# A change to a kernel

A Trainium2 kernel in Tile for eight cores. Each change is traced through the code before it is run; then its result is given, and at the end why.

## The inputs

From the reference program:

~~~python
kernel_name = 'mk_seq_preln_d1_jaxref_r8_c805de'
~~~

The reference program's inputs, by name, type and shape, before any split over the cores:

~~~text
L0_attn_x: bfloat16 [8, 512, 128]
L0_attn_ln0_g: bfloat16 [128]
L0_attn_ln0_b: bfloat16 [128]
L0_attn_ln1_g: bfloat16 [128]
L0_attn_ln1_b: bfloat16 [128]
L0_attn_time_decay: bfloat16 [128]
L0_attn_time_first: bfloat16 [128]
L0_attn_tm_k: bfloat16 [128]
L0_attn_tm_v: bfloat16 [128]
L0_attn_tm_r: bfloat16 [128]
L0_attn_Wk: bfloat16 [128, 128]
L0_attn_Wv: bfloat16 [128, 128]
L0_attn_Wr: bfloat16 [128, 128]
L0_attn_Wo: bfloat16 [128, 128]
L0_attn_cm_k: bfloat16 [128]
L0_attn_cm_r: bfloat16 [128]
L0_attn_Wck: bfloat16 [128, 512]
L0_attn_Wcv: bfloat16 [512, 128]
L0_attn_Wcr: bfloat16 [128, 128]
L0_ffn_ln1_g: bfloat16 [128]
L0_ffn_ln1_b: bfloat16 [128]
L0_ffn_ln2_g: bfloat16 [128]
L0_ffn_ln2_b: bfloat16 [128]
L0_ffn_Wq: bfloat16 [128, 128]
L0_ffn_Wk: bfloat16 [128, 128]
L0_ffn_Wv: bfloat16 [128, 128]
L0_ffn_Wo: bfloat16 [128, 128]
L0_ffn_Wg: bfloat16 [128, 8]
L0_ffn_W1: bfloat16 [8, 128, 512]
L0_ffn_b1: bfloat16 [8, 512]
L0_ffn_W2: bfloat16 [8, 512, 128]
L0_ffn_b2: bfloat16 [8, 128]
~~~

## The kernel

This version passes the check below. Lines that stand in the diff are not repeated here, as marked.

~~~python
import concourse.bass as bass
import concourse.tile as tile
from concourse import mybir
from concourse.masks import make_identity
from concourse.libnrt import PhysicalAddress, get_dma_mask_from_physical, logical_to_physical_core_id
F32 = mybir.dt.float32
BF = mybir.dt.bfloat16
HF = mybir.dt.float16
ACT = mybir.ActivationFunctionType
ALU = mybir.AluOpType
T, C, FF, E, H = 512, 128, 512, 8, 16
EPS = 1e-5
SHIFT = 40.0
def input_shard_spec():
    return {"L0_attn_x": (("core_a", "core_b", "hbm"), None, None)}
def kernel(tc, ins, outs):
    nc = tc.nc
    V, S, G, P = nc.vector, nc.scalar, nc.gpsimd, nc.tensor
    A = lambda n: ins["L0_attn_" + n]
    Fn = lambda n: ins["L0_ffn_" + n]
    out = outs[0]
    with tc.sbuf_pool(name="w", bufs=1) as wp, tc.sbuf_pool(name="a", bufs=1) as ap:
        def wt(shape, dt=BF, name=None):
            return wp.tile(shape, dt, name=name)
        def at(shape, dt=BF, name=None):
            return ap.tile(shape, dt, name=name)
        S.preload_act_table_set("natural_log_exp_and_others")
        xtok = at([128, 4, 128], BF, "xtok")
        names = [("a", "ln0_g"), ("a", "ln0_b"), ("a", "tm_k"), ("a", "tm_v"), ("a", "tm_r"),
                 ("a", "time_decay"), ("a", "time_first")]
        names2 = [("a", "ln1_g"), ("a", "ln1_b"), ("a", "cm_k"), ("a", "cm_r"),
                  ("f", "ln1_g"), ("f", "ln1_b"), ("f", "ln2_g"), ("f", "ln2_b")]
        NV, NV2 = len(names), len(names2)
# ... lines 34 to 40 stand in the diff
        make_identity(nc, ident[:])
        def load(name, src, shape, eng):
            t = wt(shape, BF, name)
            eng.dma_start(out=t[:], in_=src)
            return t
        wk = load("wk", A("Wk")[:], [128, 128], nc.scalar)
        wv = load("wv", A("Wv")[:], [128, 128], nc.sync)
        wr = load("wr", A("Wr")[:], [128, 128], nc.sync)
        wo = load("wo", A("Wo")[:], [128, 128], G)
        for i in range(NV2):
            (nc.sync if i % 2 else G).dma_start(out=vrow2[i:i + 1, :], in_=src[names2[i]][:].unsqueeze(0))
        wck = load("wck", A("Wck")[:], [128, 512], nc.sync)
        wcr = load("wcr", A("Wcr")[:], [128, 128], G)
        wcv = load("wcv", A("Wcv")[:].rearrange("(c p) d -> p c d", p=128), [128, 4, 128], nc.sync)
        fq = load("fq", Fn("Wq")[:], [128, 128], nc.sync)
        fk = load("fk", Fn("Wk")[:], [128, 128], nc.sync)
        fv = load("fv", Fn("Wv")[:], [128, 128], nc.sync)
        fo = load("fo", Fn("Wo")[:], [128, 128], nc.sync)
        fg = load("fg", Fn("Wg")[:], [128, 8], nc.sync)
        b2 = load("b2", Fn("b2")[:], [8, 128], nc.sync)
        b1r = load("b1r", Fn("b1")[:].rearrange("e (c p) -> (e c) p", p=128), [32, 128], nc.sync)
# ... lines 62 to 76 stand in the diff
        vec2 = wt([128, 8], F32, "vec2")
        hm = wt([128, 4], F32, "hm")
        b1t = wt([128, 32], F32, "b1t")
        ctxT = at([128, 512], HF, "ctxT")
# ... lines 81 to 109 stand in the diff
                V.bn_stats(out=st0[:, n, :], in_=xtok[:, n, :])
            for n in range(4):
                V.bn_aggr(out=mv0[:, n, :], in_=st0[:, n, :])
            lr0 = at([128, 2, 4], F32, "lr0")
            r0 = at([128, 2, 4], F32, "r0")
# ... lines 115 to 405 stand in the diff
                    if rank:
                        pa = PhysicalAddress.from_phys(phys[0], node_id=arm.node_id_4)
                        cc.remote_dma(every[:, rank, fs], yo[:, fs], remote_sem=cc.sems[f], pid=pa.pnc,
                                      routing_id=pa.rid,
                                      dma_engine_mask=get_dma_mask_from_physical(phys[rank], phys[0]))
                    else:
                        if f == 0:
# ... lines 413 to 418 stand in the diff
~~~

## The check

Each version is built for the chip and then run in the instruction-level simulator with its race detector on. The run must end, and the outputs must be finite and agree with the reference within bounds. A version can fail by a data race, a semaphore race, a deadlock, NaN or inf, wrong values, a read of memory that it has not written, or a refusal by the build. The simulator fills memory that was never written with NaN and refuses most reads of bytes that still belong to an earlier tile. Tile gives a tile its slot at its first write; tiles of one tag take their slots in the order in which the code first writes them, while other ready work may be reordered; a deadlock over slots is found when the kernel is built.

## Change 1, to the kernel above

~~~diff
--- before.py
+++ after.py
@@ -34,7 +34,7 @@
         vrow = wt([NV, 128], BF, "vrow")
         vrow2 = wt([NV2, 128], BF, "vrow2")
         src = {sn: (A(sn[1]) if sn[0] == "a" else Fn(sn[1])) for sn in names + names2}
-        nc.sync.dma_start(out=xtok[:], in_=A("x")[0].rearrange("(p n) c -> p n c", p=128))
+        nc.sync.dma_start(out=xtok[:].rearrange("p (f k) c -> p f k c", f=2), in_=A("x")[0].rearrange("(f p k) c -> p f k c", f=2, k=2))
         for i in range(NV):
             (nc.sync if i % 2 else nc.scalar).dma_start(out=vrow[i:i + 1, :], in_=src[names[i]][:].unsqueeze(0))
         ident = wt([128, 128], BF, "ident")
@@ -62,15 +62,15 @@
         w1 = load("w1", Fn("W1")[:].rearrange("e d f -> d e f"), [128, 8, 512], nc.sync)
         w2 = load("w2", Fn("W2")[:].rearrange("e (c p) d -> p e c d", p=128), [128, 8, 4, 128], nc.sync)
         identh = wt([128, 128], HF, "identh")
-        V.tensor_copy(out=identh[:], in_=ident[:])
         cm = wt([128, 128], BF, "cm")
         jm = wt([128, 128], BF, "jm")
         G.memset(jm[:], 1.0 / 128)
-        V.tensor_tensor(out=cm[:], in0=ident[:], in1=jm[:], op=ALU.subtract)
         eps1 = wt([128, 1], F32, "eps1")
         G.memset(eps1[:], EPS)
         eps2 = wt([128, 1], F32, "eps2")
         G.memset(eps2[:], EPS * EPS)
+        c30 = wt([128, 1], F32, "c30")
+        G.memset(c30[:], 30.0)
         every = at([128, 8, 512], BF, "every")
         G.memset(every[:], 0.0)
         vec = wt([128, 8], F32, "vec")
@@ -81,29 +81,12 @@
         xmT = at([128, 512], HF, "xmT")
         xl2 = at([128, 512], HF, "xl2")
         qT = at([128, 512], HF, "qT")
+        kf = at([128, 512], HF, "kf")
         km = at([128, 4, 512], HF, "km")
         vaug = at([128, 4, 16, 9], HF, "vaug")
         with tc.psum_pool(name="pm", bufs=8) as pm:
             def ps(shape=(128, 512), dt=F32):
                 return pm.tile(list(shape), dt, name="ps")
-            V.tensor_reduce(out=hm[:], in_=ident[:].rearrange("p (g j d) -> p j g d", g=4, j=4),
-                            axis=mybir.AxisListType.XY, op=ALU.add)
-            def stats(xc, tag):
-                sq = at([128, 512], BF, "sq" + tag)
-                S.activation(out=sq[:], in_=xc[:], func=ACT.Square)
-                var = ps()
-                P.matmul(var[:], lhsT=jm[:], rhs=sq[:], start=True, stop=True)
-                return var
-            def rstd(var, tag, scale, epst):
-                lv = at([128, 512], F32, "lv" + tag)
-                S.activation(out=lv[:], in_=var[:], func=ACT.Ln, bias=epst[:], scale=scale)
-                r = at([128, 512], F32, "rs" + tag)
-                S.activation(out=r[:], in_=lv[:], func=ACT.Exp, scale=-0.5)
-                return r
-            def affine(dst, xc, r, g, b, tag):
-                xh = at([128, 512], HF, "xh" + tag)
-                V.tensor_tensor(out=xh[:], in0=xc[:], in1=r[:], op=ALU.mult)
-                V.tensor_scalar(out=dst, in0=xh[:], scalar1=g, scalar2=b, op0=ALU.mult, op1=ALU.add)
             st0 = at([128, 4, 6], F32, "st0")
             mv0 = at([128, 4, 2], F32, "mv0")
             for n in range(4):
@@ -115,291 +98,369 @@
             S.activation(out=lr0[:, 0, :], in_=mv0[:, :, 1], func=ACT.Ln, bias=eps2[:], scale=1.0 + EPS)
             S.activation(out=lr0[:, 1, :], in_=mv0[:, :, 1], func=ACT.Ln, bias=eps1[:], scale=1.0)
             S.activation(out=r0[:], in_=lr0[:], func=ACT.Exp, scale=-0.5)
-            xbt = at([128, 4, 128], HF, "xbt")
-            xlt = at([128, 4, 128], HF, "xlt")
-            px = ps((128, 4, 128), HF)
-            for n in range(4):
-                V.tensor_scalar(out=xbt[:, n, :], in0=xtok[:, n, :], scalar1=mv0[:, n, 0:1],
-                                scalar2=r0[:, 0, n:n + 1], op0=ALU.subtract, op1=ALU.mult)
-                P.transpose(px[:, n, :], xbt[:, n, :], identh[:])
+            V.tensor_copy(out=identh[:], in_=ident[:])
             pv = ps((128, 8), BF)
             P.transpose(pv[:, :NV], vrow[:], ident[:NV, :NV])
             V.tensor_copy(out=vec[:, :NV], in_=pv[:, :NV])
             col = {sn: vec[:, i:i + 1] for i, sn in enumerate(names)}
             col.update({sn: vec2[:, i:i + 1] for i, sn in enumerate(names2)})
+            xbt = at([128, 4, 128], HF, "xbt")
+            xlt = at([128, 4, 128], HF, "xlt")
             xa = at([128, 514], HF, "xa")
             G.memset(xa[:, 0:2], 0.0)
-            V.tensor_scalar(out=xa[:, 2:514].rearrange("c (p n) -> c n p", n=4), in0=px[:],
-                            scalar1=col[("a", "ln0_g")], scalar2=col[("a", "ln0_b")], op0=ALU.mult, op1=ALU.add)
+            for f in range(2):
+                px = ps((128, 2, 128), HF)
+                for k in range(2):
+                    n = 2 * f + k
+                    V.tensor_scalar(out=xbt[:, n, :], in0=xtok[:, n, :], scalar1=mv0[:, n, 0:1],
+                                    scalar2=r0[:, 0, n:n + 1], op0=ALU.subtract, op1=ALU.mult)
+                    P.transpose(px[:, k, :], xbt[:, n, :], identh[:])
+                V.tensor_scalar(out=xa[:, 2 + 256 * f:258 + 256 * f].rearrange("c (p k) -> c k p", k=2), in0=px[:],
+                                scalar1=col[("a", "ln0_g")], scalar2=col[("a", "ln0_b")], op0=ALU.mult, op1=ALU.add)
+            def mixw(w, t, n, tag, eng):
+                wa = wt([128, n], HF, "wa" + tag)
+                wb = wt([128, n], HF, "wb" + tag)
+                eng.tensor_scalar(out=wa[:], in0=w[:], scalar1=t, scalar2=None, op0=ALU.mult)
+                eng.tensor_tensor(out=wb[:], in0=w[:], in1=wa[:], op=ALU.subtract)
+                return wa, wb
+            dw = wt([128, 1], F32, "dw")
+            S.activation(out=dw[:], in_=col[("a", "time_decay")], func=ACT.Exp)
+            V.tensor_scalar(out=dw[:], in0=dw[:], scalar1=-1.0, scalar2=None, op0=ALU.mult)
+            wka, wkb = mixw(wk, col[("a", "tm_k")], 128, "k", V)
+            wva, wvb = mixw(wv, col[("a", "tm_v")], 128, "v", G)
+            wra, wrb = mixw(wr, col[("a", "tm_r")], 128, "r", G)
+            def hv(t, f, o=0):
+                return t[:, o + 256 * f:o + 256 * f + 256]
+            def mix2(wa, wb, x, f, pt):
+                P.matmul(pt, lhsT=wa, rhs=hv(x, f, 2), start=True, stop=False)
+                P.matmul(pt, lhsT=wb, rhs=hv(x, f, 1), start=False, stop=True)
+            pp = at([128, 512], F32, "pp")
+            ar = at([128, 4, 512], HF, "ar")
+            gg = at([128, 512], F32, "gg")
+            G.memset(ar[:, 0, 0:1], 0.0)
+            G.memset(gg[:, 0:1], 0.0)
+            ku = at([128, 512], F32, "ku")
+            e1 = at([128, 512], F32, "e1")
+            e2 = at([128, 512], HF, "e2")
+            ff = at([128, 2, 512], HF, "ff")
+            vb = at([128, 512], HF, "vb")
+            sr = at([128, 512], F32, "sr")
+            srh = at([128, 512], HF, "srh")
+            ab = at([128, 2, 514], HF, "ab")
+            G.memset(ab[:, :, 0:2], 0.0)
+            ev = at([128, 512], HF, "ev")
+            fv2 = at([128, 512], HF, "fv2")
+            den = at([128, 512], HF, "den")
+            ld = at([128, 512], F32, "ld")
+            rd = at([128, 512], HF, "rd")
+            num = at([128, 512], HF, "num")
+            rwkv = at([128, 512], HF, "rwkv")
+            kp, vp, rp = [None] * 2, [None] * 2, [None] * 2
+            HH = range(2)
+            for f in HH:
+                kp[f] = ps((128, 256))
+                mix2(wka[:], wkb[:], xa, f, kp[f][:])
+                V.tensor_tensor_scan(out=hv(pp, f), data0=dw[:].broadcast_to([128, 256]), data1=kp[f][:],
+                                     initial=-1e38 if f == 0 else pp[:, 255:256], op0=ALU.add, op1=ALU.max)
+                lo = 1 if f == 0 else 256
+                hi = 256 * f + 256
+                S.activation(out=hv(ku, f), in_=kp[f][:], func=ACT.Identity, bias=col[("a", "time_first")])
+                V.scalar_tensor_tensor(out=ar[:, 0, lo:hi], in0=pp[:, lo - 1:hi - 1], scalar=dw[:], in1=pp[:, lo:hi],
+                                       op0=ALU.add, op1=ALU.subtract)
+                S.activation(out=hv(e1, f), in_=hv(ar[:, 0, :], f), func=ACT.Exp)
+                V.tensor_tensor(out=hv(ar[:, 1, :], f), in0=kp[f][:], in1=hv(pp, f), op=ALU.subtract)
+                S.activation(out=hv(e2, f), in_=hv(ar[:, 1, :], f), func=ACT.Exp)
+                G.tensor_tensor(out=gg[:, lo:hi], in0=ku[:, lo:hi], in1=pp[:, lo - 1:hi - 1], op=ALU.subtract)
+                vp[f] = ps((128, 256))
+                mix2(wva[:], wvb[:], xa, f, vp[f][:])
+                S.activation(out=hv(vb, f), in_=vp[f][:], func=ACT.Copy)
+                V.tensor_tensor_scan(out=hv(ab[:, 1, :], f, 2), data0=hv(e1, f), data1=hv(e2, f),
+                                     initial=0.0 if f == 0 else ab[:, 1, 257:258], op0=ALU.mult, op1=ALU.add)
+                V.tensor_tensor(out=hv(ev, f), in0=hv(e2, f), in1=hv(vb, f), op=ALU.mult)
+                V.tensor_tensor_scan(out=hv(ab[:, 0, :], f, 2), data0=hv(e1, f), data1=hv(ev, f),
+                                     initial=0.0 if f == 0 else ab[:, 0, 257:258], op0=ALU.mult, op1=ALU.add)
+                V.tensor_scalar(out=hv(ar[:, 2, :], f), in0=hv(gg, f), scalar1=-1.0, scalar2=0.0, op0=ALU.mult, op1=ALU.min)
+                V.tensor_scalar(out=hv(ar[:, 3, :], f), in0=hv(gg, f), scalar1=0.0, scalar2=None, op0=ALU.min)
+                fsl = slice(256 * f, hi)
+                S.activation(out=ff[:, :, fsl], in_=ar[:, 2:4, fsl], func=ACT.Exp)
+                G.tensor_tensor(out=hv(fv2, f), in0=ff[:, 1, fsl], in1=hv(vb, f), op=ALU.mult)
+                V.tensor_tensor(out=hv(den, f), in0=ff[:, 0, fsl], in1=hv(ab[:, 1, :], f, 1), op=ALU.mult)
+                V.tensor_tensor(out=hv(den, f), in0=hv(den, f), in1=ff[:, 1, fsl], op=ALU.add)
+                S.activation(out=hv(ld, f), in_=hv(den, f), func=ACT.Ln)
+                S.activation(out=hv(rd, f), in_=hv(ld, f), func=ACT.Exp, scale=-1.0)
+                rp[f] = ps((128, 256))
+                mix2(wra[:], wrb[:], xa, f, rp[f][:])
+                S.activation(out=hv(sr, f), in_=rp[f][:], func=ACT.Relu, bias=c30[:])
+                S.activation(out=hv(sr, f), in_=hv(sr, f), func=ACT.Exp, scale=-1.0, bias=c30[:])
+                S.activation(out=hv(sr, f), in_=hv(sr, f), func=ACT.Ln, bias=1.0)
+                S.activation(out=hv(srh, f), in_=hv(sr, f), func=ACT.Exp, scale=-1.0)
+                V.tensor_tensor(out=hv(num, f), in0=ff[:, 0, fsl], in1=hv(ab[:, 0, :], f, 1), op=ALU.mult)
+                V.tensor_tensor(out=hv(num, f), in0=hv(num, f), in1=hv(fv2, f), op=ALU.add)
+                V.tensor_tensor(out=hv(num, f), in0=hv(num, f), in1=hv(srh, f), op=ALU.mult)
+                V.tensor_tensor(out=hv(rwkv, f), in0=hv(num, f), in1=hv(rd, f), op=ALU.mult)
             for n in range(4):
                 G.tensor_scalar(out=xlt[:, n, :], in0=xtok[:, n, :], scalar1=mv0[:, n, 0:1],
                                 scalar2=r0[:, 1, n:n + 1], op0=ALU.subtract, op1=ALU.mult)
-            def mixw(w, t, n, tag):
-                wa = wt([128, n], HF, "wa" + tag)
-                wb = wt([128, n], HF, "wb" + tag)
-                G.tensor_scalar(out=wa[:], in0=w[:], scalar1=t, scalar2=None, op0=ALU.mult)
-                G.tensor_tensor(out=wb[:], in0=w[:], in1=wa[:], op=ALU.subtract)
-                return wa, wb
-            wka, wkb = mixw(wk, col[("a", "tm_k")], 128, "k")
-            wva, wvb = mixw(wv, col[("a", "tm_v")], 128, "v")
-            wra, wrb = mixw(wr, col[("a", "tm_r")], 128, "r")
             pv2 = ps((128, 8), BF)
             P.transpose(pv2[:], vrow2[:], ident[:NV2, :NV2])
             V.tensor_copy(out=vec2[:], in_=pv2[:])
-            wcka, wckb = mixw(wck, col[("a", "cm_k")], 512, "ck")
-            wcra, wcrb = mixw(wcr, col[("a", "cm_r")], 128, "cr")
             wom = wt([128, 1], F32, "wom")
             V.tensor_reduce(out=wom[:], in_=wo[:], axis=mybir.AxisListType.X, op=ALU.add)
             V.tensor_scalar(out=wom[:], in0=wom[:], scalar1=-1.0 / 128, scalar2=None, op0=ALU.mult)
             woc = wt([128, 128], HF, "woc")
             V.tensor_scalar(out=woc[:], in0=wo[:], scalar1=wom[:], scalar2=None, op0=ALU.add)
-            dw = wt([128, 1], F32, "dw")
-            S.activation(out=dw[:], in_=col[("a", "time_decay")], func=ACT.Exp)
-            V.tensor_scalar(out=dw[:], in0=dw[:], scalar1=-1.0, scalar2=None, op0=ALU.mult)
-            def mix2(wa, wb, x, pt):
-                P.matmul(pt, lhsT=wa, rhs=x[:, 2:514], start=True, stop=False)
-                P.matmul(pt, lhsT=wb, rhs=x[:, 1:513], start=False, stop=True)
-            kp, vp, rp = ps(), ps(), ps()
-            mix2(wka[:], wkb[:], xa, kp[:])
-            mix2(wva[:], wvb[:], xa, vp[:])
-            mix2(wra[:], wrb[:], xa, rp[:])
-            pp = at([128, 512], F32, "pp")
-            ar = at([128, 4, 512], HF, "ar")
-            gg = at([128, 512], HF, "gg")
-            G.memset(ar[:, 0, 0:1], 0.0)
-            G.memset(gg[:, 0:1], 0.0)
-            V.tensor_tensor_scan(out=pp[:], data0=dw[:].broadcast_to([128, 512]), data1=kp[:],
-                                 initial=-1e38, op0=ALU.add, op1=ALU.max)
-            V.scalar_tensor_tensor(out=ar[:, 0, 1:512], in0=pp[:, 0:511], scalar=dw[:], in1=pp[:, 1:512],
-                                   op0=ALU.add, op1=ALU.subtract)
-            V.tensor_tensor(out=ar[:, 1, :], in0=kp[:], in1=pp[:], op=ALU.subtract)
-            e1 = at([128, 512], F32, "e1")
-            e2 = at([128, 512], HF, "e2")
-            S.activation(out=e1[:], in_=ar[:, 0, :], func=ACT.Exp)
-            S.activation(out=e2[:], in_=ar[:, 1, :], func=ACT.Exp)
-            V.scalar_tensor_tensor(out=gg[:, 1:512], in0=kp[:, 1:512], scalar=col[("a", "time_first")],
-                                   in1=pp[:, 0:511], op0=ALU.add, op1=ALU.subtract)
-            V.tensor_scalar(out=ar[:, 2, :], in0=gg[:], scalar1=-1.0, scalar2=0.0, op0=ALU.mult, op1=ALU.min)
-            V.tensor_scalar(out=ar[:, 3, :], in0=gg[:], scalar1=0.0, scalar2=None, op0=ALU.min)
-            ff = at([128, 2, 512], HF, "ff")
-            S.activation(out=ff[:], in_=ar[:, 2:4, :], func=ACT.Exp)
-            vb = at([128, 512], HF, "vb")
-            S.activation(out=vb[:], in_=vp[:], func=ACT.Copy)
-            er = at([128, 512], F32, "er")
-            S.activation(out=er[:], in_=rp[:], func=ACT.Exp, scale=-1.0)
-            sr = at([128, 512], F32, "sr")
-            V.tensor_scalar(out=sr[:], in0=er[:], scalar1=1e13, scalar2=1.0, op0=ALU.min, op1=ALU.add)
-            ab = at([128, 2, 514], HF, "ab")
-            G.memset(ab[:, :, 0:2], 0.0)
-            V.tensor_tensor_scan(out=ab[:, 1, 2:514], data0=e1[:], data1=e2[:], initial=0.0, op0=ALU.mult, op1=ALU.add)
-            ev = at([128, 512], HF, "ev")
-            V.tensor_tensor(out=ev[:], in0=e2[:], in1=vb[:], op=ALU.mult)
-            V.tensor_tensor_scan(out=ab[:, 0, 2:514], data0=e1[:], data1=ev[:], initial=0.0, op0=ALU.mult, op1=ALU.add)
-            den = at([128, 512], HF, "den")
-            V.tensor_tensor(out=den[:], in0=ff[:, 0, :], in1=ab[:, 1, 1:513], op=ALU.mult)
-            V.tensor_tensor(out=den[:], in0=den[:], in1=ff[:, 1, :], op=ALU.add)
-            dsr = at([128, 512], F32, "dsr")
-            V.tensor_tensor(out=dsr[:], in0=den[:], in1=sr[:], op=ALU.mult)
-            ld = at([128, 512], F32, "ld")
-            S.activation(out=ld[:], in_=dsr[:], func=ACT.Ln)
-            rd = at([128, 512], F32, "rd")
-            S.activation(out=rd[:], in_=ld[:], func=ACT.Exp, scale=-1.0)
-            num = at([128, 512], HF, "num")
-            fv2 = at([128, 512], HF, "fv2")
-            V.tensor_tensor(out=fv2[:], in0=ff[:, 1, :], in1=vb[:], op=ALU.mult)
-            V.tensor_tensor(out=num[:], in0=ff[:, 0, :], in1=ab[:, 0, 1:513], op=ALU.mult)
-            V.tensor_tensor(out=num[:], in0=num[:], in1=fv2[:], op=ALU.add)
-            rwkv = at([128, 512], HF, "rwkv")
-            V.tensor_tensor(out=rwkv[:], in0=num[:], in1=rd[:], op=ALU.mult)
-            x1c = ps()
-            P.matmul(x1c[:], lhsT=woc[:], rhs=rwkv[:], start=True, stop=False)
-            xx1 = ps()
-            P.matmul(xx1[:], lhsT=wo[:], rhs=rwkv[:], start=True, stop=False)
-            for n in range(4):
-                tv = lambda t: t[:].rearrange("c (p n) -> c n p", n=4)[:, n, :]
-                P.matmul(tv(x1c), lhsT=xlt[:, n, :], rhs=identh[:], start=False, stop=(n == 3))
-            for n in range(4):
-                P.matmul(tv(xx1), lhsT=xlt[:, n, :], rhs=identh[:], start=False, stop=False)
-                P.matmul(tv(xx1), lhsT=xtok[:, n, :], rhs=ident[:], start=False, stop=(n == 3))
-            xx1s = at([128, 512], F32, "xx1s")
-            S.activation(out=xx1s[:], in_=xx1[:], func=ACT.Copy)
-            var1 = stats(x1c, "1")
-            r1 = rstd(var1, "1", 1.0, eps1)
+            wcra, wcrb = mixw(wcr, col[("a", "cm_r")], 128, "cr", G)
+            wcka, wckb = mixw(wck, col[("a", "cm_k")], 512, "ck", G)
+            V.tensor_reduce(out=hm[:], in_=ident[:].rearrange("p (g j d) -> p j g d", g=4, j=4),
+                            axis=mybir.AxisListType.XY, op=ALU.add)
+            V.tensor_tensor(out=cm[:], in0=ident[:], in1=jm[:], op=ALU.subtract)
+            sq = at([128, 512], BF, "sq")
+            lv = at([128, 512], F32, "lv")
+            rs = at([128, 2, 512], F32, "rs")
+            xh = at([128, 512], HF, "xh")
             xcm = at([128, 514], HF, "xcm")
             G.memset(xcm[:, 0:2], 0.0)
-            affine(xcm[:, 2:514], x1c, r1, col[("a", "ln1_g")], col[("a", "ln1_b")], "1")
-            rrp = ps()
-            mix2(wcra[:], wcrb[:], xcm, rrp[:])
-            er2 = at([128, 512], F32, "er2")
-            S.activation(out=er2[:], in_=rrp[:], func=ACT.Exp, scale=-1.0)
-            V.tensor_scalar(out=er2[:], in0=er2[:], scalar1=1e13, scalar2=1.0, op0=ALU.min, op1=ALU.add)
-            S.activation(out=er2[:], in_=er2[:], func=ACT.Ln)
+            s2 = at([128, 512], F32, "s2")
             sg = at([128, 512], HF, "sg")
-            S.activation(out=sg[:], in_=er2[:], func=ACT.Exp, scale=-1.0)
-            kv = ps()
             kk = at([128, 4, 512], HF, "kk")
-            for c in range(4):
-                kc = ps()
-                mix2(wcka[:, c * 128:(c + 1) * 128], wckb[:, c * 128:(c + 1) * 128], xcm, kc[:])
-                if c % 2 == 0:
-                    S.activation(out=kk[:, c, :], in_=kc[:], func=ACT.Relu)
-                    V.tensor_tensor(out=kk[:, c, :], in0=kk[:, c, :], in1=kk[:, c, :], op=ALU.mult)
-                else:
-                    V.tensor_scalar(out=kk[:, c, :], in0=kc[:], scalar1=0.0, scalar2=None, op0=ALU.max)
-                    S.activation(out=kk[:, c, :], in_=kk[:, c, :], func=ACT.Square)
-                P.matmul(kv[:], lhsT=wcv[:, c, :], rhs=kk[:, c, :], start=(c == 0), stop=(c == 3))
             rk = at([128, 512], F32, "rk")
-            V.tensor_tensor(out=rk[:], in0=kv[:], in1=sg[:], op=ALU.mult)
-            V.tensor_tensor(out=xmT[:], in0=rk[:], in1=xx1s[:], op=ALU.add)
-            xc2 = ps()
-            P.matmul(xc2[:], lhsT=cm[:], rhs=xmT[:], start=True, stop=True)
-            var2 = stats(xc2, "2")
-            rB2 = rstd(var2, "2b", 1.0 + EPS, eps2)
-            rA2 = rstd(var2, "2a", 1.0, eps1)
             hT = at([128, 512], HF, "hT")
-            affine(hT[:], xc2, rB2, col[("f", "ln1_g")], col[("f", "ln1_b")], "2")
-            V.tensor_tensor(out=xl2[:], in0=xc2[:], in1=rA2[:], op=ALU.mult)
-            qp, kp2, vp2 = ps(), ps(), ps((128, 4, 128))
-            P.matmul(qp[:], lhsT=fq[:], rhs=hT[:], start=True, stop=True)
-            P.matmul(kp2[:], lhsT=fk[:], rhs=hT[:], start=True, stop=True)
-            S.activation(out=qT[:], in_=qp[:], func=ACT.Copy)
-            for j in range(4):
-                if j % 2 == 0:
-                    V.tensor_scalar(out=km[:, j, :], in0=kp2[:], scalar1=hm[:, j:j + 1], scalar2=None, op0=ALU.mult)
-                else:
-                    S.activation(out=km[:, j, :], in_=kp2[:], func=ACT.Copy, scale=hm[:, j:j + 1])
-            for n in range(4):
-                P.matmul(vp2[:, n, :], lhsT=hT[:, n * 128:(n + 1) * 128], rhs=fv[:], start=True, stop=True)
             G.memset(vaug[:], 1.0)
-            for n in range(4):
-                V.tensor_copy(out=vaug[:, n, :, 0:8], in_=vp2[:, n, :].rearrange("p (h d) -> p h d", d=8))
+            def var_of(xc, f):
+                S.activation(out=hv(sq, f), in_=xc, func=ACT.Square)
+                var = ps((128, 256))
+                P.matmul(var[:], lhsT=jm[:], rhs=hv(sq, f), start=True, stop=True)
+                return var
+            def rstd(var, f, i, scale, epst):
+                S.activation(out=hv(lv, f), in_=var[:], func=ACT.Ln, bias=epst[:], scale=scale)
+                S.activation(out=hv(rs[:, i, :], f), in_=hv(lv, f), func=ACT.Exp, scale=-0.5)
+            for f in HH:
+                tv = lambda t, k: t[:].rearrange("c (p k) -> c k p", k=2)[:, k, :]
+                x1c = ps((128, 256))
+                P.matmul(x1c[:], lhsT=woc[:], rhs=hv(rwkv, f), start=True, stop=False)
+                xx1 = ps((128, 256))
+                for k in range(2):
+                    P.matmul(tv(x1c, k), lhsT=xlt[:, 2 * f + k, :], rhs=identh[:], start=False, stop=(k == 1))
+                P.matmul(xx1[:], lhsT=wo[:], rhs=hv(rwkv, f), start=True, stop=False)
+                for k in range(2):
+                    P.matmul(tv(xx1, k), lhsT=xlt[:, 2 * f + k, :], rhs=identh[:], start=False, stop=False)
+                    P.matmul(tv(xx1, k), lhsT=xtok[:, 2 * f + k, :], rhs=ident[:], start=False, stop=(k == 1))
+                var1 = var_of(x1c[:], f)
+                rstd(var1, f, 0, 1.0, eps1)
+                V.tensor_tensor(out=hv(xh, f), in0=x1c[:], in1=hv(rs[:, 0, :], f), op=ALU.mult)
+                V.tensor_scalar(out=hv(xcm, f, 2), in0=hv(xh, f), scalar1=col[("a", "ln1_g")],
+                                scalar2=col[("a", "ln1_b")], op0=ALU.mult, op1=ALU.add)
+                kv = ps((128, 256))
+                for c in range(4):
+                    kc = ps((128, 256))
+                    mix2(wcka[:, c * 128:(c + 1) * 128], wckb[:, c * 128:(c + 1) * 128], xcm, f, kc[:])
+                    S.activation(out=hv(kk[:, c, :], f), in_=kc[:], func=ACT.Relu)
+                    V.tensor_tensor(out=hv(kk[:, c, :], f), in0=hv(kk[:, c, :], f), in1=hv(kk[:, c, :], f), op=ALU.mult)
+                    P.matmul(kv[:], lhsT=wcv[:, c, :], rhs=hv(kk[:, c, :], f), start=(c == 0), stop=(c == 3))
+                rrp = ps((128, 256))
+                mix2(wcra[:], wcrb[:], xcm, f, rrp[:])
+                S.activation(out=hv(s2, f), in_=rrp[:], func=ACT.Relu, bias=c30[:])
+                S.activation(out=hv(s2, f), in_=hv(s2, f), func=ACT.Exp, scale=-1.0, bias=c30[:])
+                S.activation(out=hv(s2, f), in_=hv(s2, f), func=ACT.Ln, bias=1.0)
+                S.activation(out=hv(sg, f), in_=hv(s2, f), func=ACT.Exp, scale=-1.0)
+                V.tensor_tensor(out=hv(rk, f), in0=kv[:], in1=hv(sg, f), op=ALU.mult)
+                V.tensor_tensor(out=hv(xmT, f), in0=hv(rk, f), in1=xx1[:], op=ALU.add)
+                xc2 = ps((128, 256))
+                P.matmul(xc2[:], lhsT=cm[:], rhs=hv(xmT, f), start=True, stop=True)
+                var2 = var_of(xc2[:], f)
+                rstd(var2, f, 0, 1.0 + EPS, eps2)
+                V.tensor_tensor(out=hv(xh, f), in0=xc2[:], in1=hv(rs[:, 0, :], f), op=ALU.mult)
+                V.tensor_scalar(out=hv(hT, f), in0=hv(xh, f), scalar1=col[("f", "ln1_g")],
+                                scalar2=col[("f", "ln1_b")], op0=ALU.mult, op1=ALU.add)
+                kp2, qp, vp2 = ps((128, 256)), ps((128, 256)), ps((128, 2, 128))
+                P.matmul(kp2[:], lhsT=fk[:], rhs=hv(hT, f), start=True, stop=True)
+                P.matmul(qp[:], lhsT=fq[:], rhs=hv(hT, f), start=True, stop=True)
+                S.activation(out=hv(kf, f), in_=kp2[:], func=ACT.Copy)
+                V.tensor_copy(out=hv(qT, f), in_=qp[:])
+                for j in range(4):
+                    V.tensor_scalar(out=hv(km[:, j, :], f), in0=hv(kf, f), scalar1=hm[:, j:j + 1], scalar2=None,
+                                    op0=ALU.mult)
+                for k in range(2):
+                    n = 2 * f + k
+                    P.matmul(vp2[:, k, :], lhsT=hT[:, n * 128:(n + 1) * 128], rhs=fv[:], start=True, stop=True)
+                V.tensor_copy(out=vaug[:, 2 * f:2 * f + 2, :, 0:8], in_=vp2[:].rearrange("p n (h d) -> p n h d", d=8))
+                rstd(var2, f, 1, 1.0, eps1)
+                V.tensor_tensor(out=hv(xl2, f), in0=xc2[:], in1=hv(rs[:, 1, :], f), op=ALU.mult)
         zz = wt([1, 512], BF, "zz")
         G.memset(zz[:], 0.0)
-        with tc.psum_pool(name="pc", bufs=1) as pc, tc.psum_pool(name="psc", bufs=3) as psc, \
-                tc.sbuf_pool(name="et", bufs=4) as ep:
-            ctx = [pc.tile([128, 2, 16, 9], F32, name="ctx%d" % i, padded_shape=[128, 512]) if False else
-                   pc.tile([128, 2, 16, 9], F32, name="ctx%d" % i) for i in range(2)]
-            for i in range(2):
-                P.matmul(ctx[i][:].rearrange("p a h d -> p (a h d)"), lhsT=zz[:, 0:128], rhs=zz[:, 0:288],
-                         start=True, stop=False, skip_group_check=True)
-            for j in range(4):
-                for gp in range(2):
-                    for kt in range(4):
-                        sp = psc.tile([128, 2, 512], F32, name="sp")
-                        for gi in range(2):
-                            g = gp * 2 + gi
-                            P.matmul(sp[:, gi, :], lhsT=km[32 * g:32 * g + 32, j, kt * 128:(kt + 1) * 128],
-                                     rhs=qT[32 * g:32 * g + 32, :], start=True, stop=True,
-                                     tile_position=(32 * g, 0))
-                        et = ep.tile([128, 2, 512], BF, name="et")
-                        S.activation(out=et[:], in_=sp[:], func=ACT.Exp, scale=8.0 ** -0.5, bias=-SHIFT)
-                        for gi in range(2):
-                            h = 4 * (gp * 2 + gi) + j
-                            for qt in range(4):
-                                P.matmul(ctx[qt // 2][:, qt % 2, h, :], lhsT=et[:, gi, qt * 128:(qt + 1) * 128],
-                                         rhs=vaug[:, kt, h, :], start=False, stop=(kt == 3),
-                                         skip_group_check=True)
-            rz = at([128, 4, 16], F32, "rz")
-            ctok = at([128, 4, 128], HF, "ctok")
-            for i in range(2):
-                V.reciprocal(out=rz[:, 2 * i:2 * i + 2, :], in_=ctx[i][:, :, :, 8])
-                V.tensor_tensor(out=ctok[:, 2 * i:2 * i + 2, :].rearrange("p a (h d) -> p (a h) d", d=8),
-                                in0=ctx[i][:, :, :, 0:8].rearrange("p a h d -> p (a h) d"),
-                                in1=rz[:, 2 * i:2 * i + 2, :].rearrange("p a h -> p (a h)").unsqueeze(2).broadcast_to([128, 32, 8]),
+        ones = wt([128, 1], BF, "ones")
+        G.memset(ones[:], 1.0)
+        def tk(t, f, k):
+            return t[:, 256 * f:256 * f + 256].rearrange("c (p k) -> c k p", k=2)[:, k, :]
+        rz = at([128, 4, 16], F32, "rz")
+        ctok = at([128, 4, 128], HF, "ctok")
+        st2 = at([128, 4, 6], F32, "st2")
+        mv2 = at([128, 4, 2], F32, "mv2")
+        r2 = at([128, 4, 1], F32, "r2")
+        ve = at([128, 4, 1], F32, "ve")
+        mh = wt([128, 4, 1], F32, "mh")
+        G.memset(mh[:], -0.5)
+        xh2 = at([128, 4, 128], HF, "xh2")
+        mT = at([128, 512], HF, "mT")
+        top = at([128, 4, 8], F32, "top")
+        ts = at([128, 4], F32, "ts")
+        lgs = at([128, 4, 8], F32, "lgs")
+        dl = at([128, 4, 8], F32, "dl")
+        mk = at([128, 4, 8], F32, "mk")
+        gate = at([128, 4, 8], F32, "gate")
+        gateb = at([128, 4, 8], HF, "gateb")
+        gT = at([8, 4, 128], HF, "gT")
+        acc = at([128, 4, 128], F32, "acc")
+        yo = at([128, 512], BF, "yo")
+        ok = at([128, 2, 32], F32, "ok")
+        okc = at([128, 2], F32, "okc")
+        okb = at([128, 2], BF, "okb")
+        flag = at([1, 1], mybir.dt.int32, "flag")
+        with tc.psum_pool(name="psc", bufs=2) as psc, tc.psum_pool(name="pcx", bufs=2) as pcx, \
+                tc.psum_pool(name="pps", bufs=2) as pps, tc.sbuf_pool(name="et", bufs=4) as ep, \
+                tc.sbuf_pool(name="hh", bufs=8) as hp:
+            def sc2():
+                return psc.tile([128, 2, 512], F32, name="sc")
+            def ph(shape, dt=F32):
+                return pps.tile(list(shape), dt, name="ph")
+            ctx = []
+            for f in range(2):
+                c = pcx.tile([128, 512], F32, name="ctx")
+                P.matmul(c[:, 0:288], lhsT=zz[:, 0:128], rhs=zz[:, 0:288], start=True, stop=False, skip_group_check=True)
+                ctx.append(c[:, 0:288].rearrange("p (a h d) -> p a h d", a=2, h=16))
+            def att(f, j, gp, kp_):
+                sp = sc2()
+                for gi in range(2):
+                    g = 2 * gp + gi
+                    for i in range(2):
+                        kt = 2 * kp_ + i
+                        P.matmul(sp[:, gi, 256 * i:256 * i + 256],
+                                 lhsT=km[32 * g:32 * g + 32, j, kt * 128:(kt + 1) * 128],
+                                 rhs=qT[32 * g:32 * g + 32, 256 * f:256 * f + 256], start=True, stop=True,
+                                 tile_position=(32 * g, 0))
+                et = ep.tile([128, 2, 512], BF, name="et")
+                S.activation(out=et[:], in_=sp[:], func=ACT.Exp, scale=8.0 ** -0.5, bias=-SHIFT)
+                for gi in range(2):
+                    h = 4 * (2 * gp + gi) + j
+                    for i in range(2):
+                        ev_ = et[:, gi, 256 * i:256 * i + 256].rearrange("p (q k) -> p k q", k=2)
+                        kt = 2 * kp_ + i
+                        for k in range(2):
+                            P.matmul(ctx[f][:, k, h, :], lhsT=ev_[:, k, :], rhs=vaug[:, kt, h, :],
+                                     start=False, stop=(kt == 3), skip_group_check=True)
+            def post_a(f, cx):
+                ns = slice(2 * f, 2 * f + 2)
+                V.reciprocal(out=rz[:, ns, :], in_=cx[:, :, :, 8])
+                V.tensor_tensor(out=ctok[:, ns, :].rearrange("p a (h d) -> p (a h) d", d=8),
+                                in0=cx[:, :, :, 0:8].rearrange("p a h d -> p (a h) d"),
+                                in1=rz[:, ns, :].rearrange("p a h -> p (a h)").unsqueeze(2).broadcast_to([128, 32, 8]),
                                 op=ALU.mult)
-        with tc.psum_pool(name="pn", bufs=4) as pn, tc.psum_pool(name="py", bufs=3) as py, \
-                tc.sbuf_pool(name="hh", bufs=8) as hp:
-            def ps2(shape=(128, 512), dt=F32):
-                return pn.tile(list(shape), dt, name="ps2")
-            pb = ps2((128, 32), BF)
+                pct = ph((128, 256), HF)
+                for k in range(2):
+                    P.transpose(pct[:, k * 128:(k + 1) * 128], ctok[:, 2 * f + k, :], identh[:])
+                V.tensor_copy(out=ctxT[:, 256 * f:256 * f + 256], in_=pct[:])
+                x2 = ph((128, 2, 128))
+                for k in range(2):
+                    P.matmul(x2[:, k, :], lhsT=tk(xl2, f, k), rhs=identh[:], start=True, stop=False)
+                    P.matmul(x2[:, k, :], lhsT=ctxT[:, 256 * f + 128 * k:256 * f + 128 * k + 128], rhs=fo[:],
+                             start=False, stop=True)
+                    V.bn_stats(out=st2[:, 2 * f + k, :], in_=x2[:, k, :])
+                for k in range(2):
+                    V.bn_aggr(out=mv2[:, 2 * f + k, :], in_=st2[:, 2 * f + k, :])
+                V.tensor_scalar(out=ve[:, ns, :], in0=mv2[:, ns, 1:2], scalar1=EPS, scalar2=None, op0=ALU.add)
+                G.tensor_tensor(out=r2[:, ns, :], in0=ve[:, ns, :], in1=mh[:, ns, :], op=ALU.pow)
+                pm2 = ph((128, 2, 128), HF)
+                for k in range(2):
+                    n = 2 * f + k
+                    V.tensor_scalar(out=xh2[:, n, :], in0=x2[:, k, :], scalar1=mv2[:, n, 0:1], scalar2=r2[:, n, :],
+                                    op0=ALU.subtract, op1=ALU.mult)
+                    P.transpose(pm2[:, k, :], xh2[:, n, :], identh[:])
+                V.tensor_scalar(out=mT[:, 256 * f:256 * f + 256], in0=pm2[:].rearrange("c k p -> c (k p)"),
+                                scalar1=col[("f", "ln2_g")], scalar2=col[("f", "ln2_b")], op0=ALU.mult, op1=ALU.add)
+                lg = ph((128, 2, 8))
+                for k in range(2):
+                    n = 2 * f + k
+                    P.matmul(lg[:, k, :], lhsT=mT[:, n * 128:n * 128 + 128], rhs=fg[:], start=True, stop=True)
+                V.tensor_copy(out=lgs[:, ns, :], in_=lg[:])
+                for k in range(2):
+                    V.max(out=top[:, 2 * f + k, :], in_=lgs[:, 2 * f + k, :])
+                V.tensor_tensor(out=ts[:, ns], in0=top[:, ns, 0], in1=top[:, ns, 1], op=ALU.add)
+                V.scalar_tensor_tensor(out=dl[:, ns, :], in0=lgs[:, ns, :], scalar=-2.0,
+                                       in1=ts[:, ns].unsqueeze(2).broadcast_to([128, 2, 8]), op0=ALU.mult, op1=ALU.add)
+                V.tensor_tensor(out=mk[:, ns, :], in0=lgs[:, ns, :],
+                                in1=top[:, ns, 1].unsqueeze(2).broadcast_to([128, 2, 8]), op=ALU.is_ge)
+                return x2
+            def post_b(f, x2, tanh):
+                ns = slice(2 * f, 2 * f + 2)
+                if tanh:
+                    S.activation(out=dl[:, ns, :], in_=dl[:, ns, :], func=ACT.Tanh, scale=-0.5)
+                    V.tensor_scalar(out=dl[:, ns, :], in0=dl[:, ns, :], scalar1=0.5, scalar2=0.5, op0=ALU.mult, op1=ALU.add)
+                else:
+                    V.tensor_scalar(out=dl[:, ns, :], in0=dl[:, ns, :], scalar1=30.0, scalar2=None, op0=ALU.min)
+                    S.activation(out=dl[:, ns, :], in_=dl[:, ns, :], func=ACT.Exp)
+                    V.tensor_scalar(out=dl[:, ns, :], in0=dl[:, ns, :], scalar1=1.0, scalar2=None, op0=ALU.add)
+                    V.reciprocal(out=dl[:, ns, :], in_=dl[:, ns, :])
+                V.tensor_tensor(out=gate[:, ns, :], in0=dl[:, ns, :], in1=mk[:, ns, :], op=ALU.mult)
+                V.tensor_copy(out=gateb[:, ns, :], in_=gate[:, ns, :])
+                pg = ph((8, 2, 128), HF)
+                for k in range(2):
+                    P.transpose(pg[:, k, :], gateb[:, 2 * f + k, :], identh[:])
+                V.tensor_copy(out=gT[:, ns, :], in_=pg[:])
+                pr = ph((128, 2, 128))
+                for k in range(2):
+                    P.matmul(pr[:, k, :], lhsT=tk(xl2, f, k), rhs=identh[:], start=True, stop=False)
+                    P.matmul(pr[:, k, :], lhsT=ctxT[:, 256 * f + 128 * k:256 * f + 128 * k + 128], rhs=fo[:],
+                             start=False, stop=False)
+                    P.matmul(pr[:, k, :], lhsT=tk(xmT, f, k), rhs=identh[:], start=False, stop=False)
+                    P.matmul(pr[:, k, :], lhsT=gT[:, 2 * f + k, :], rhs=b2[:], start=False, stop=True)
+                V.tensor_copy(out=acc[:, ns, :], in_=pr[:])
+            def expert(e, fs, last):
+                w = 256 * len(fs)
+                lo = 256 * fs[0]
+                hts = []
+                for c in range(4):
+                    if c % 2 == 0:
+                        h1 = sc2()
+                    P.matmul(h1[:, c % 2, 0:w], lhsT=w1[:, e, c * 128:(c + 1) * 128], rhs=mT[:, lo:lo + w], start=True, stop=True)
+                    ht = hp.tile([128, 512], BF, name="ht")
+                    S.activation(out=ht[:, 0:w], in_=h1[:, c % 2, 0:w], func=ACT.Gelu_apprx_tanh,
+                                 bias=b1t[:, e * 4 + c:e * 4 + c + 1])
+                    hts.append(ht)
+                yp = pcx.tile([128, 512], F32, name="ctx")[:].rearrange("p (n c) -> p n c", n=4)
+                for n in range(2 * len(fs)):
+                    for c in range(4):
+                        P.matmul(yp[:, n, :], lhsT=hts[c][:, n * 128:n * 128 + 128], rhs=w2[:, e, c, :],
+                                 start=(c == 0), stop=(c == 3))
+                for n in range(2 * len(fs)):
+                    m = 2 * fs[0] + n
+                    V.scalar_tensor_tensor(out=(yo[:, m * 128:(m + 1) * 128] if m // 2 in last else acc[:, m, :]),
+                                           in0=yp[:, n, :], scalar=gate[:, m, e:e + 1],
+                                           in1=acc[:, m, :], op0=ALU.mult, op1=ALU.add)
+            pb = ph((128, 32), BF)
             P.transpose(pb[:], b1r[:], ident[:32, :32])
             V.tensor_copy(out=b1t[:], in_=pb[:])
-            pct = ps2((128, 512), HF)
-            for n in range(4):
-                P.transpose(pct[:, n * 128:(n + 1) * 128], ctok[:, n, :], identh[:])
-            V.tensor_copy(out=ctxT[:], in_=pct[:])
-            fom = wt([128, 1], F32, "fom")
-            V.tensor_reduce(out=fom[:], in_=fo[:], axis=mybir.AxisListType.X, op=ALU.add)
-            V.tensor_scalar(out=fom[:], in0=fom[:], scalar1=-1.0 / 128, scalar2=None, op0=ALU.mult)
-            foc = wt([128, 128], HF, "foc")
-            V.tensor_scalar(out=foc[:], in0=fo[:], scalar1=fom[:], scalar2=None, op0=ALU.add)
-            x2c = ps2()
-            P.matmul(x2c[:], lhsT=ident[:], rhs=xl2[:], start=True, stop=False)
-            P.matmul(x2c[:], lhsT=foc[:], rhs=ctxT[:], start=False, stop=True)
-            sq = at([128, 512], BF, "sq3")
-            S.activation(out=sq[:], in_=x2c[:], func=ACT.Square)
-            var = ps2()
-            P.matmul(var[:], lhsT=jm[:], rhs=sq[:], start=True, stop=True)
-            lv = at([128, 512], F32, "lv3")
-            S.activation(out=lv[:], in_=var[:], func=ACT.Ln, bias=eps1[:])
-            r3 = at([128, 512], F32, "rs3")
-            S.activation(out=r3[:], in_=lv[:], func=ACT.Exp, scale=-0.5)
-            xh3 = at([128, 512], HF, "xh3")
-            V.tensor_tensor(out=xh3[:], in0=x2c[:], in1=r3[:], op=ALU.mult)
-            mT = at([128, 512], HF, "mT")
-            V.tensor_scalar(out=mT[:], in0=xh3[:], scalar1=col[("f", "ln2_g")], scalar2=col[("f", "ln2_b")],
-                            op0=ALU.mult, op1=ALU.add)
-            def tk(t, n):
-                f, k = divmod(n, 2)
-                return t[:, 256 * f:256 * f + 256].rearrange("c (p k) -> c k p", k=2)[:, k, :]
-            lg = ps2((128, 4, 8))
-            for n in range(4):
-                P.matmul(lg[:, n, :], lhsT=tk(mT, n), rhs=fg[:], start=True, stop=True)
-            lgs = at([128, 4, 8], F32, "lgs")
-            V.tensor_copy(out=lgs[:], in_=lg[:])
-            top = at([128, 4, 8], F32, "top")
-            for n in range(4):
-                V.max(out=top[:, n, :], in_=lgs[:, n, :])
-            ts = at([128, 4], F32, "ts")
-            V.tensor_tensor(out=ts[:], in0=top[:, :, 0], in1=top[:, :, 1], op=ALU.add)
-            dl = at([128, 4, 8], F32, "dl")
-            V.scalar_tensor_tensor(out=dl[:], in0=lgs[:], scalar=-2.0, in1=ts[:].unsqueeze(2).broadcast_to([128, 4, 8]),
-                                   op0=ALU.mult, op1=ALU.add)
-            mk = at([128, 4, 8], F32, "mk")
-            V.tensor_tensor(out=mk[:], in0=lgs[:], in1=top[:, :, 1].unsqueeze(2).broadcast_to([128, 4, 8]), op=ALU.is_ge)
-            V.tensor_scalar(out=dl[:], in0=dl[:], scalar1=30.0, scalar2=None, op0=ALU.min)
-            S.activation(out=dl[:], in_=dl[:], func=ACT.Exp)
-            V.tensor_scalar(out=dl[:], in0=dl[:], scalar1=1.0, scalar2=None, op0=ALU.add)
-            V.reciprocal(out=dl[:], in_=dl[:])
-            gate = at([128, 4, 8], F32, "gate")
-            V.tensor_tensor(out=gate[:], in0=dl[:], in1=mk[:], op=ALU.mult)
-            gateb = at([128, 4, 8], HF, "gateb")
-            V.tensor_copy(out=gateb[:], in_=gate[:])
-            gT = at([8, 4, 128], HF, "gT")
-            pg = ps2((8, 4, 128), HF)
-            for n in range(4):
-                P.transpose(pg[:, n, :], gateb[:, n, :], identh[:])
-            V.tensor_copy(out=gT[:], in_=pg[:])
-            pr = py.tile([128, 4, 128], F32, name="py")
-            for n in range(4):
-                P.matmul(pr[:, n, :], lhsT=tk(xmT, n), rhs=ident[:], start=True, stop=False)
-                P.matmul(pr[:, n, :], lhsT=tk(xl2, n), rhs=ident[:], start=False, stop=False)
-                P.matmul(pr[:, n, :], lhsT=tk(ctxT, n), rhs=fo[:], start=False, stop=False)
-                P.matmul(pr[:, n, :], lhsT=gT[:, n, :], rhs=b2[:], start=False, stop=True)
-            acc = at([128, 4, 128], F32, "acc")
-            V.tensor_copy(out=acc[:], in_=pr[:])
-            yo = at([128, 512], BF, "yo")
-            for e in range(8):
-                hts = []
-                for c in range(4):
-                    h1 = ps2()
-                    P.matmul(h1[:], lhsT=w1[:, e, c * 128:(c + 1) * 128], rhs=mT[:], start=True, stop=True)
-                    ht = hp.tile([128, 512], BF, name="ht")
-                    S.activation(out=ht[:], in_=h1[:], func=ACT.Gelu_apprx_tanh, bias=b1t[:, e * 4 + c:e * 4 + c + 1])
-                    hts.append(ht)
-                yp = py.tile([128, 4, 128], F32, name="py")
-                for n in range(4):
-                    for c in range(4):
-                        P.matmul(yp[:, n, :], lhsT=tk(hts[c], n), rhs=w2[:, e, c, :],
-                                 start=(c == 0), stop=(c == 3))
-                for n in range(4):
-                    V.scalar_tensor_tensor(out=(acc[:, n, :] if e < 7 else yo[:, n * 128:(n + 1) * 128]),
-                                           in0=yp[:, n, :], scalar=gate[:, n, e:e + 1],
-                                           in1=acc[:, n, :], op0=ALU.mult, op1=ALU.add)
+            steps = [(j, gp, kq) for j in range(4) for gp in range(2) for kq in range(2)]
+            with tc.manual_schedule(engines={mybir.EngineType.Activation}):
+                for st_ in steps:
+                    att(0, *st_)
+                x20 = post_a(0, ctx[0])
+                for i, st_ in enumerate(steps):
+                    if i == 9:
+                        post_b(0, x20, False)
+                    att(1, *st_)
+                x21 = post_a(1, ctx[1])
+                expert(0, [0], [])
+                expert(1, [0], [])
+                post_b(1, x21, True)
+                for e in range(2, 8):
+                    expert(e, [0, 1], [0] if e == 7 else [])
+                expert(0, [1], [])
+                expert(1, [1], [1])
         with tc.collective(replica_groups=[list(range(8))], shared_outs=[every[:]], sems=2) as cc:
             for f in range(2):
                 fs = slice(256 * f, 256 * f + 256)
-                for arm in tc.SwitchCoreId([mybir.EngineType.Pool]):
+                ov = out[:].rearrange("r (f p k) c -> f p r (k c)", f=2, k=2)[f]
+                for arm in tc.SwitchCoreId([mybir.EngineType.Pool, mybir.EngineType.SP]):
                     rank = arm.logical % 8
                     base = arm.logical - rank
                     phys = [logical_to_physical_core_id(base + r, arm.node_id_4) for r in range(8)]
@@ -413,6 +474,5 @@
                             cc.wait_entry_barrier(synchronizes=[every[:]])
                         n = sum(bin(get_dma_mask_from_physical(p, phys[0])).count("1") for p in phys[1:])
                         cc.wait_inc(cc.sems[f], n, acquire=[every[:, :, fs]])
-                ov = out[:].rearrange("r (f p k) c -> f p r (k c)", f=2, k=2)[f]
-                nc.scalar.dma_start(out=ov[:, 0, :], in_=yo[:, fs])
-                nc.sync.dma_start(out=ov[:, 1:8, :], in_=every[:, 1:8, fs])
+                        nc.sync.dma_start(out=ov[:, 0, :], in_=yo[:, fs])
+                        nc.sync.dma_start(out=ov[:, 1:8, :], in_=every[:, 1:8, fs])
~~~

### Trace

1. Hunks in order.
   - `xtok` load: token layout becomes `(f p k)`.
   - `identh`/`cm` writes move later; `c30` and `kf` are added; the helpers `stats`, `rstd`, `affine` go.
   - Front half: WKV, channel mix and q/k/v are split into halves f=0,1 of 256 columns; PSUM tag `ps` (8 slots), tiles `(128,256)`.
   - Attention, norm 2, gates and experts share pools `psc` (2), `pcx` (2), `pps` (2), `et` (4), `hh` (8), with Activation under `manual_schedule`.
   - Tail: `SwitchCoreId` takes Pool and SP, and both output DMAs move into the rank 0 arm.

2. Token layout. `xtok[p, 2f+k]` now holds token 256f+2p+k. For f=0, `px[:, k, p]` is written to `xa[:, 2:258]` viewed `c (p k) -> c k p`, so token 2p+k lands at column 2+2p+k. For f=1 the range is 258:514. `mix2` reads `hv(x,f,2)` and `hv(x,f,1)`: f=0 reads 2..257 and 1..256, f=1 reads 258..513 and 257..512. Column 1 comes from `G.memset(xa[:, 0:2], 0.0)`. Each column has a writer.

3. Moved reads. `identh` is copied from `ident` before the first transpose with `identh`. `vec` is filled before `col[...]` is read. `vec2`, `wom`, `woc`, `cm`, `hm`, `xlt` are all written before the second `for f in HH`. Removed names (`er`, `dsr`, `xx1s`, `foc`, `sq3`) have no reader left.

4. Scans across the halves. f=0: `pp[0:256]`, initial -1e38. f=1: initial `pp[:, 255:256]`, the last column of f=0. `ar[:,0]` takes lo=1, hi=256, then 256..512 with `in0=pp[255:511]`; column 0 is memset. `gg` follows the same bounds and reads `ku`. The `ab` scans write 2..257, then start from `ab[:,1,257:258]` and `ab[:,0,257:258]`, which are the carries. Is an fp16 initial legal? The Trainium skill's page "DVE: scalar operands, raw-bit mode, write accounting and state across instructions" has a pointer scalar read at its own dtype, fp16 included, and it is the only pointer here. A builder check on `initial` is not visible.

5. GpSimd operands. `gg` uses `ku`, `pp`; `fv2` uses `ff`, `vb`; `r2` uses `ve`, `mh`; all in SBUF. None names PSUM. `ALU.pow` on two fp32 tensors on GpSimd is not covered by the Trainium skill, so its acceptance stays a risk. In value, (var+EPS)^-0.5 with positive input is finite.

6. Numbers. Relu(r+30), then exp(30-that), gives exp(-r) capped near 1e13; Ln(1+..) and exp(-..) give sigmoid. At t=0, `gg`=0 so both `ff` are 1 and `ab`=0: `den`=1. Later either ff1=1 or ff0=1 with the running sum at least about 1, so `den` stays about 1 to 513, and its fp16 reciprocal stays normal. No log of zero appears.

7. `ps` slots. Does half 1 run out of 8? In code order the second loop holds x1c, xx1, var1; then xx1, kv, kc; then xc2, var2, kp2, qp, vp2. That is at most about five live, and each is released by a later reader. A program-order schedule exists.

8. Accumulation. `x1c` starts with a 256-column matmul, so its bits are set before the strided `tv` matmuls with `start=False`; `xx1` likewise in its own bank. `x2[:,0,:]` is complete before `x2[:,1,:]` issues `start=True`, and cleared bits leave data alone. `pr`, `yp` and `h1` keep the same pattern. In `ctx`, one 288-column zero start is followed only by `start=False`; 2*16*9=288 fits.

9. PSUM space. `psc` 2 × 4096 B = 4 banks, `pcx` 2, `pps` 2: 8 in total. In `att`, bank gi is written by row group g=2gp+gi only, both for i=0 and i=1, so two row tiles do not share a bank.

10. Attention indices. `sp[:, gi, 256i:..]` holds keys of kt=2kp_+i and queries of half f. `ev_` picks query 2q+k, so `ctx[f][q,k,h]` is token 256f+2q+k. `vaug[:, kt]` comes from `hT[:, n*128..]`, the contiguous key block matching `km`. `ctxT` column 256f+128k+q pairs with `tk(xl2,f,k)`. `mT` has the same (k p) order, and `lg` and `hts` slice it by 128. First step (0,0,0), middle (2,0,0), last (3,1,1) give heads 0/4, 2/6, 11/15, all within 16.

11. Rotation in the last phase. `pps`: pb, pct, x2, pm2, lg, then pg and pr in `post_b`. pm2 takes pct's slot after the `ctxT` copy; lg needs a slot of x2 or pm2, and x2's last read is the `xh2` op. Is `x2` still read in `post_b`? It is passed but never named in its body, so no long hold arises. `pcx`: the first `yp` follows `post_a(0)`, the second follows `post_a(1)`, and both precede it in code. `psc` and `et` drain by an Exp in the same order; `hh` holds 4 tiles per expert. Activation in program order waits only on earlier code, so no cycle appears.

12. Experts. Half 0 gets e=0,1, then 2..7; e=7 with `last=[0]` sends m=0,1 to `yo` and m=2,3 to `acc`. Half 1 gets 2..7, then 0, then 1 with `last=[1]`, which writes `yo` m=2,3. All eight occur once per half. With fs=[1], `mT[256:512]` fills `ht[0:256]`, and m=2+n picks the right gate. `acc[:, ns]` is written by `post_b(f)` before its first read. Tanh: 0.5·tanh(-dl/2)+0.5 equals 1/(1+e^dl).

13. SBUF. Weights come to about 28 KiB, activations about 85 KiB, `et` 8 KiB, `hh` 8 KiB; far under about 208 KiB. `ok`, `okc`, `okb` and `flag` are neither written nor read.

14. Tail. Only rank 0 now writes `out`. Do other ranks matter? Remote DMAs go only to `phys[0]`, so before the change other ranks stored zeros from `every` in slots 1..7 and could not match a gathered reference. The compared output is therefore rank 0's; a finiteness check of other ranks' unwritten `out` cannot be ruled out from the printed lines. For rank 0, `cc.wait_inc(..., acquire=[every[:, :, fs]])` precedes the SP read of `every[:, 1:8, fs]`, and SP is listed among the switch engines. `yo` is complete from Vector before `ov[:, 0, :]` is written. `ov` is viewed (k c), matching `yo` columns 128m.

15. Weighing. No certain fault was found. The riskiest new access is SP's read of `every` inside the arm, closed by `acquire=[every[:, :, fs]]`. Residual risks are builder rules for `pow` on GpSimd, the fp16 `initial`, and SP DMAs in an arm that only one rank runs. A pass is the forecast.

Verdict before the run: it passes the check (chance of passing: 72 in 100).

### Result

The version passed the check.

## Why change 1 passed

A near version failed with a data race:

~~~text
concourse.bass_interp.WorkerRaceCondition: Worker process crashed during simulation: 1 (exit code 1), 2 (exit code 1), 3 (exit code 1), 4 (exit code 1), 5 (exit code 1), 6 (exit code 1), 7 (exit code 1), 8 (exit code 1)
[cut]
~~~

From that version to this one (the hunks that bear on the fault; one other is left out):

~~~diff
--- before.py
+++ after.py
@@ -329,18 +329,24 @@
                 P.matmul(c[:, 0:288], lhsT=zz[:, 0:128], rhs=zz[:, 0:288], start=True, stop=False, skip_group_check=True)
                 ctx.append(c[:, 0:288].rearrange("p (a h d) -> p a h d", a=2, h=16))
-            def att(f, j, kt):
+            def att(f, j, gp, kp_):
                 sp = sc2()
-                spv = sp[:].rearrange("p a (b q) -> p (a b) q", b=2)
-                for g in range(4):
-                    P.matmul(spv[:, g, :], lhsT=km[32 * g:32 * g + 32, j, kt * 128:(kt + 1) * 128],
-                             rhs=qT[32 * g:32 * g + 32, 256 * f:256 * f + 256], start=True, stop=True,
-                             tile_position=(32 * g, 0))
-                et = ep.tile([128, 4, 256], BF, name="et")
-                S.activation(out=et[:], in_=spv, func=ACT.Exp, scale=8.0 ** -0.5, bias=-SHIFT)
-                for g in range(4):
-                    ev_ = et[:, g, :].rearrange("p (q k) -> p k q", k=2)
-                    for k in range(2):
-                        P.matmul(ctx[f][:, k, 4 * g + j, :], lhsT=ev_[:, k, :], rhs=vaug[:, kt, 4 * g + j, :],
-                                 start=False, stop=(kt == 3), skip_group_check=True)
+                for gi in range(2):
+                    g = 2 * gp + gi
+                    for i in range(2):
+                        kt = 2 * kp_ + i
+                        P.matmul(sp[:, gi, 256 * i:256 * i + 256],
+                                 lhsT=km[32 * g:32 * g + 32, j, kt * 128:(kt + 1) * 128],
+                                 rhs=qT[32 * g:32 * g + 32, 256 * f:256 * f + 256], start=True, stop=True,
+                                 tile_position=(32 * g, 0))
+                et = ep.tile([128, 2, 512], BF, name="et")
+                S.activation(out=et[:], in_=sp[:], func=ACT.Exp, scale=8.0 ** -0.5, bias=-SHIFT)
+                for gi in range(2):
+                    h = 4 * (2 * gp + gi) + j
+                    for i in range(2):
+                        ev_ = et[:, gi, 256 * i:256 * i + 256].rearrange("p (q k) -> p k q", k=2)
+                        kt = 2 * kp_ + i
+                        for k in range(2):
+                            P.matmul(ctx[f][:, k, h, :], lhsT=ev_[:, k, :], rhs=vaug[:, kt, h, :],
+                                     start=False, stop=(kt == 3), skip_group_check=True)
             def post_a(f, cx):
                 ns = slice(2 * f, 2 * f + 2)
~~~

The riskiest place is `att`, which packs K=32 matmuls with `tile_position=(32 * g, 0)`. `P.matmul(sp[:, gi, 256 * i:256 * i + 256], ...)` with `g = 2 * gp + gi` keeps it right. Each `sp[:, gi, :]` is 512 fp32 = 2048 B, one bank, and both of its writes (i=0, 1) come from the same row group.

The near version wrote `spv[:, g, :]`, 256 fp32 = 1024 B per g. Row groups 0 and 1 shared the first bank and 2 and 3 the second, on the same 128 partitions.

The deciding rule is from the Trainium skill's page "PSUM — Partial Sum Buffer": different row tiles may not access one bank at the same time, and software must order them. Tile gives two TensorE instructions queue order only, which does not cover this case.

The near run ended in `WorkerRaceCondition` in workers 1 to 8. Its message is cut and names no pair, so the likely pair is two such matmuls, g=0 against g=1 or g=2 against g=3. The printed differing lines change only that packing and the loops that follow from it; the hunk left out is not shown, and the `steps` list must match the new arguments of `att`. On a chip the near form risks `PSUM_COLLISION` or wrong sums (not run). A next pass over the same slot first waits for the Exp that reads `sp`.

The trace in hindsight. Step 9 decided it: "bank gi is written by row group g=2gp+gi only ... so two row tiles do not share a bank", exactly what the near version lacked. Step 15 nevertheless names SP's read of `every` as "the riskiest new access"; the near run shows that the packing in `att` was the place that broke.

Step 13's "activations about 85 KiB" recounts to about 79 KiB; nothing turns on it. Step 11's "`psc` and `et` drain by an Exp" is false for `et`: the Exp writes `et`, and the `ctx` matmuls are its last readers. `psc` is drained by the Exp in `att` and by the Gelu in `expert`. These readers stand before the next use of the slot in the code, so the step's conclusion holds. The counts 288, 8 banks, heads 0/4, 2/6, 11/15 and eight experts per half hold.

For build and simulator the result settles the open doubts of steps 4, 5 and 14: the fp16 `initial`, `ALU.pow` on GpSimd, and output DMAs in rank 0's arm with `out` unwritten elsewhere. It settles none of them for the chip.

To carry over. When row-tiled matmuls with different `tile_position` rows are repacked in PSUM, compute the bank of each output slice and check that no bank receives writes from two row groups without an ordering between them.
